# A change to a kernel

A Trainium2 kernel in Tile. Each change is traced through the code before it is run; then its result is given, and at the end why.

## The inputs

From the reference program:

~~~python
kernel_name = 'mk_adj_preln_d2_adj_512_cae5a0'
def setup_inputs(seed: int = 0):
    np.random.seed(seed)
    _w = jnp.asarray
    def _rec_inputs():
        import jax
        import jax.numpy as jnp
        _gk = jax.random.key(seed)
        x = -0.0002928 + 1 * jax.random.normal(jax.random.fold_in(_gk, 1), (4096, 512), jnp.float32)
        _w = (1.0 + jnp.arange(4096, dtype=jnp.float32)) ** -0.5
        _w = _w / _w.mean()
        _pij = jnp.clip(0.000976562 * _w[:, None] * _w[None, :], 0.0, 1.0)
        _a = jax.random.uniform(jax.random.fold_in(_gk, 2), (4096, 4096)) < _pij
        _af = _a.astype(jnp.float32)
        adj = _af
        return x, adj
    x, adj = _rec_inputs()
    def _L0_gnn_setup():
        import jax, jax.numpy as jnp
        import numpy as np
        N = 8192
        D_IN = 512
        D_OUT = 512
        NEG_BIG = -9000000000000000.0
        key = jax.random.key(seed)
        kx, ka, kw, kb, kn, ke = jax.random.split(key, 6)
        x = jax.random.normal(kx, (N, D_IN), dtype=jnp.float32)
        adj = (jax.random.uniform(ka, (N, N)) > 0.9).astype(jnp.float32)
        stdv = 1.0 / np.sqrt(D_OUT)
        weight = jax.random.uniform(kw, (D_IN, D_OUT), minval=-stdv, maxval=stdv, dtype=jnp.float32)
        bias = jax.random.uniform(kb, (D_OUT,), minval=-stdv, maxval=stdv, dtype=jnp.float32)
        node_w = jax.random.uniform(kn, (D_IN, 1), minval=-1.0, maxval=1.0, dtype=jnp.float32)
        stdv_e = 1.0 / np.sqrt(D_IN)
        edge_w = jax.random.uniform(ke, (D_IN, D_IN), minval=-stdv_e, maxval=stdv_e, dtype=jnp.float32)
        return {'x': x, 'adj': adj, 'weight': weight, 'bias': bias, 'node_w': node_w, 'edge_w': edge_w}
    _L0_gnn_all = _L0_gnn_setup()
    _L0_gnn_in = {k: v for k, v in _L0_gnn_all.items() if k in ('weight', 'bias', 'node_w', 'edge_w', )}
    del _L0_gnn_all
    def _L1_gnn_setup():
        import jax, jax.numpy as jnp
        import numpy as np
        N, IN_DIM, H, D = (4096, 512, 8, 64)
        NEG = -1000000000.0
        key = jax.random.key(seed)
        k1, k2, k3, k4, k5, k6 = jax.random.split(key, 6)
        data = jax.random.normal(k1, (N, IN_DIM), dtype=jnp.float32)
        r = jax.random.uniform(k2, (N, N), dtype=jnp.float32)
        connectivity = jnp.where(r < 0.05, 0.0, NEG).astype(jnp.float32)
        lim_w = float(np.sqrt(6.0 / (IN_DIM + H * D)))
        W = jax.random.uniform(k3, (H * D, IN_DIM), jnp.float32, -lim_w, lim_w)
        b = jnp.zeros((H * D,), jnp.float32)
        lim_p = float(np.sqrt(6.0 / (H * D + 1)))
        src_proj = jax.random.uniform(k4, (1, H, D), jnp.float32, -lim_p, lim_p)
        trg_proj = jax.random.uniform(k5, (1, H, D), jnp.float32, -lim_p, lim_p)
        return {'data': data, 'connectivity': connectivity, 'W': W, 'b': b, 'src_proj': src_proj, 'trg_proj': trg_proj}
    _L1_gnn_all = _L1_gnn_setup()
    _L1_gnn_in = {k: v for k, v in _L1_gnn_all.items() if k in ('W', 'b', 'src_proj', 'trg_proj', )}
    del _L1_gnn_all
    return {
        "x": x,
        "adj": adj,
        "L0_gnn_weight": _L0_gnn_in["weight"],
        "L0_gnn_bias": _L0_gnn_in["bias"],
        "L0_gnn_node_w": _L0_gnn_in["node_w"],
        "L0_gnn_edge_w": _L0_gnn_in["edge_w"],
        "L1_gnn_W": _L1_gnn_in["W"],
        "L1_gnn_b": _L1_gnn_in["b"],
        "L1_gnn_src_proj": _L1_gnn_in["src_proj"],
        "L1_gnn_trg_proj": _L1_gnn_in["trg_proj"],
    }
~~~

## The kernel

This version passes the check below.

~~~python
from contextlib import ExitStack
import concourse.bass as bass
import concourse.tile as tile
from concourse import bass_isa, mybir
from concourse._compat import with_exitstack
from concourse.masks import make_identity
FP = mybir.dt.float32
AF = mybir.ActivationFunctionType
ALU = mybir.AluOpType
AX = mybir.AxisListType
PSUM = bass.MemoryType.PSUM
DRAM = bass.MemoryType.DRAM
P = 128
NEG_BIG = -9000000000000000.0
EPS = 1e-5
SLOPE = 0.01
def row_bcast(ap, n, offset=0):
    return bass.AP(tensor=ap.tensor, offset=ap.offset + offset, ap=[[0, P], [1, n]])
@with_exitstack
def kernel_body(
    ctx: ExitStack,
    tc: tile.TileContext,
    x: bass.AP,
    adj: bass.AP,
    adj_t: bass.AP,
    weight: bass.AP,
    bias: bass.AP,
    node_w: bass.AP,
    edge_w: bass.AP,
    w1t: bass.AP,
    b1: bass.AP,
    src_proj: bass.AP,
    trg_proj: bass.AP,
    out: bass.AP,
):
    nc = tc.nc
    N, F = x.shape
    H, D = 8, 64
    HG = 4
    NT = N // P
    KC = F // P
    BL = 512
    NB = N // BL
    TB = BL // P
    const = ctx.enter_context(tc.tile_pool(name="const", bufs=1))
    dram = ctx.enter_context(tc.tile_pool(name="dram", bufs=1, space=DRAM))
    ident = const.tile([P, P], FP, name="ident")
    make_identity(nc, ident)
    eps = const.tile([P, 1], FP, name="eps")
    nc.vector.memset(eps, EPS)
    x1 = dram.tile([N, F], FP, name="x1")
    z_d = dram.tile([H * NT, P], FP, name="z_d")
    def relu_layernorm(h, xt, pool):
        st = pool.tile([P, 6], FP, name="st")
        nc.vector.bn_stats(st, xt)
        mv = pool.tile([P, 2], FP, name="mv")
        nc.vector.bn_aggr(mv, st)
        sd = pool.tile([P, 1], FP, name="sd")
        nc.scalar.activation(sd, mv[:, 1:2], AF.Sqrt, bias=eps)
        rs = pool.tile([P, 1], FP, name="rs")
        nc.vector.reciprocal(rs, sd)
        mr = pool.tile([P, 1], FP, name="mr")
        nc.vector.scalar_tensor_tensor(mr, mv[:, 0:1], -1.0, rs, op0=ALU.mult, op1=ALU.mult)
        nc.scalar.activation(h, xt, AF.Relu, bias=mr, scale=rs)
    e_d = dram.tile([N, N], FP, name="e_d")
    mx_d = dram.tile([NT, P], FP, name="mx_d")
    l0 = ExitStack()
    big = l0.enter_context(tc.tile_pool(name="l0", bufs=1))
    sup = big.tile([P, NT, F], FP, name="sup")
    na = big.tile([P, NT], FP, name="na")
    bias_b = big.tile([P, F], FP, name="bias_b")
    nc.scalar.dma_start(bias_b, row_bcast(bias, F))
    ones = big.tile([P, 1], FP, name="ones")
    nc.vector.memset(ones, 1.0)
    first = ExitStack()
    hep = first.enter_context(tc.tile_pool(name="het", bufs=1))
    he_t = hep.tile([P, KC, N], FP, name="he_t")
    with tc.tile_pool(name="w0", bufs=1) as wp, tc.tile_pool(name="a0", bufs=2) as ap_, tc.tile_pool(
        name="a0s", bufs=4
    ) as sp, tc.tile_pool(name="a0p", bufs=2, space=PSUM) as pp, tc.tile_pool(
        name="a0l", bufs=1, space=PSUM
    ) as lp:
        we = wp.tile([P, KC, F], FP, name="we")
        ws = wp.tile([P, KC, F], FP, name="ws")
        nw = wp.tile([P, KC], FP, name="nw")
        nc.scalar.dma_start(we, edge_w.rearrange("(k p) f -> p k f", p=P))
        nc.scalar.dma_start(ws, weight.rearrange("(k p) f -> p k f", p=P))
        nc.scalar.dma_start(nw, node_w)
        lg = lp.tile([P, NT], FP, name="lg")
        for b in range(NB):
            h_t = ap_.tile([P, KC, BL], FP, name="h_t")
            for j in range(TB):
                t = b * TB + j
                xt = sp.tile([P, F], FP, name="xt")
                nc.sync.dma_start(xt, x[t * P:(t + 1) * P, :])
                h = sp.tile([P, F], FP, name="h", bufs=2)
                relu_layernorm(h, xt, sp)
                pt = pp.tile([P, KC, P], FP, name="pt")
                for k in range(KC):
                    nc.tensor.transpose(pt[:, k, :], h[:, k * P:(k + 1) * P], ident)
                nc.vector.tensor_copy(h_t[:, :, j * P:(j + 1) * P], pt)
            for d in range(KC):
                pe = pp.tile([P, BL], FP, name="pe")
                for k in range(KC):
                    nc.tensor.matmul(pe, we[:, k, d * P:(d + 1) * P], h_t[:, k, :],
                                     start=(k == 0), stop=(k == KC - 1))
                nc.scalar.copy(he_t[:, d, b * BL:(b + 1) * BL], pe)
            for j in range(TB):
                t = b * TB + j
                ps = pp.tile([P, F], FP, name="ps")
                for k in range(KC):
                    nc.tensor.matmul(ps, h_t[:, k, j * P:(j + 1) * P], ws[:, k, :],
                                     start=(k == 0), stop=(k == KC - 1))
                for k in range(KC):
                    nc.tensor.matmul(lg[:, t:t + 1], h_t[:, k, j * P:(j + 1) * P], nw[:, k:k + 1],
                                     start=(k == 0), stop=(k == KC - 1))
                nc.vector.tensor_copy(sup[:, t, :], ps)
        m1 = sp.tile([P, 1], FP, name="m1")
        nc.vector.tensor_reduce(m1, lg, AX.X, ALU.max)
        m2 = sp.tile([P, 1], FP, name="m2")
        nc.gpsimd.partition_all_reduce(m2, m1, P, bass_isa.ReduceOp.max)
        m3 = sp.tile([P, 1], FP, name="m3")
        nc.vector.tensor_scalar(m3, m2, -1.0, None, ALU.mult)
        s1 = sp.tile([P, 1], FP, name="s1")
        nc.scalar.activation(na, lg, AF.Exp, bias=m3, accum_out=s1)
        s2 = sp.tile([P, 1], FP, name="s2")
        nc.gpsimd.partition_all_reduce(s2, s1, P, bass_isa.ReduceOp.add)
        s3 = sp.tile([P, 1], FP, name="s3")
        nc.vector.reciprocal(s3, s2)
        nc.vector.tensor_scalar(na, na, s3, None, ALU.mult)
    with tc.tile_pool(name="mx", bufs=1) as mxp, tc.tile_pool(name="b_a", bufs=6) as adjp, tc.tile_pool(
        name="b_e", bufs=4
    ) as esp, tc.tile_pool(name="b_m", bufs=2) as mkp, tc.tile_pool(name="b_s", bufs=2) as sp, tc.tile_pool(
        name="b_p", bufs=6, space=PSUM
    ) as p_e, tc.tile_pool(name="b_x", bufs=1, space=PSUM) as p_x:
        rm = mxp.tile([P, NT, NB], FP, name="rm")
        acc = mxp.tile([P, N], FP, name="acc")
        for i in range(NB):
            for j in range(i, NB):
                cols = slice(j * BL, (j + 1) * BL)
                for t in range(i * TB, (i + 1) * TB):
                    rows = slice(t * P, (t + 1) * P)
                    ar = adjp.tile([P, BL], FP, name="ar")
                    nc.sync.dma_start(ar, adj[rows, cols])
                    pe = p_e.tile([P, BL], FP, name="pe")
                    for k in range(KC):
                        nc.tensor.matmul(pe, he_t[:, k, rows], he_t[:, k, cols],
                                         start=(k == 0), stop=(k == KC - 1))
                    es = esp.tile([P, BL], FP, name="es")
                    nc.scalar.copy(es, pe)
                    nc.gpsimd.dma_start(e_d[rows, cols], es)
                    mk = mkp.tile([P, BL], FP, name="mk")
                    nc.vector.tensor_scalar(mk, ar, 0.0, NEG_BIG, ALU.is_le, ALU.mult)
                    nc.vector.tensor_tensor_reduce(mk, pe, mk, 1.0, NEG_BIG, ALU.add, ALU.max,
                                                   rm[:, t, j:j + 1])
                    if j > i:
                        ac = adjp.tile([P, BL], FP, name="ac")
                        nc.sync.dma_start(ac, adj_t[rows, cols])
                        mc = mkp.tile([P, BL], FP, name="mc")
                        nc.vector.tensor_scalar(mc, ac, 0.0, NEG_BIG, ALU.is_le, ALU.mult)
                        if t == 0:
                            nc.vector.tensor_tensor(acc[:, cols], pe, mc, ALU.add)
                        else:
                            nc.vector.tensor_tensor(mc, pe, mc, ALU.add)
                            nc.vector.tensor_tensor(acc[:, cols], acc[:, cols], mc, ALU.max)
            mx = sp.tile([P, TB], FP, name="mx")
            nc.vector.tensor_reduce(mx, rm[:, i * TB:(i + 1) * TB, i:NB], AX.X, ALU.max)
            if i > 0:
                pc = p_x.tile([P, TB, P], FP, name="pc")
                for j in range(TB):
                    t = i * TB + j
                    nc.tensor.transpose(pc[:, j, :], acc[:, t * P:(t + 1) * P], ident)
                cm = sp.tile([P, TB], FP, name="cm")
                nc.vector.tensor_reduce(cm, pc, AX.X, ALU.max)
                nc.vector.tensor_tensor(mx, mx, cm, ALU.max)
            pm = p_x.tile([TB, P], FP, name="pm")
            nc.tensor.transpose(pm, mx, ident)
            ms = sp.tile([TB, P], FP, name="ms")
            nc.vector.tensor_copy(ms, pm)
            nc.gpsimd.dma_start(mx_d[i * TB:(i + 1) * TB, :], ms)
    first.close()
    with tc.tile_pool(name="c_e", bufs=9) as etp, tc.tile_pool(name="c_b", bufs=4) as ebp, tc.tile_pool(
        name="c_a", bufs=12
    ) as adjp, tc.tile_pool(name="c_w", bufs=3) as wkp, tc.tile_pool(name="c_t", bufs=3) as atp, tc.tile_pool(
        name="c_m", bufs=2
    ) as mxp, tc.tile_pool(name="c_o", bufs=4) as iop, tc.tile_pool(name="c_s", bufs=2) as sp, tc.tile_pool(
        name="c_p", bufs=1, space=PSUM
    ) as p_o, tc.tile_pool(name="c_q", bufs=3, space=PSUM) as p_t, tc.tile_pool(
        name="c_r", bufs=1, space=PSUM
    ) as p_r, tc.manual_schedule():
        steps = [(b, m) for b in range(NB) for m in range(NT)]
        blk = {}
        src, aj, ex, at = {}, {}, {}, {}
        def rows_of(m):
            return slice(m * P, (m + 1) * P)
        def load(b, m):
            cols = slice(b * BL, (b + 1) * BL)
            if m == 0:
                mb = mxp.tile([P, BL], FP, name="mb")
                nc.gpsimd.dma_start(mb, row_bcast(mx_d, BL, b * BL))
                blk[b] = [mb, None, None, None]
            if m // TB <= b:
                et = etp.tile([P, BL], FP, name="et")
                nc.sync.dma_start(et, e_d[rows_of(m), cols])
                src[b, m] = et
            elif m % TB == 0:
                eb = ebp.tile([P, TB, BL], FP, name="eb")
                nc.sync.dma_start(eb, e_d[cols, m * P:m * P + BL].rearrange("(j p) f -> p j f", p=P))
                for i in range(TB):
                    src[b, m + i] = eb
            a = adjp.tile([P, BL], FP, name="a")
            nc.sync.dma_start(a, adj_t[rows_of(m), cols])
            aj[b, m] = a
        def turn(b, m):
            if m // TB > b:
                eb = src[b, m]
                pt = p_t.tile([P, BL], FP, name="pt")
                q = m % TB * P
                for j in range(TB):
                    nc.tensor.transpose(pt[:, j * P:(j + 1) * P], eb[:, j, q:q + P], ident)
                src[b, m] = pt
        def exps(b, m):
            mk = wkp.tile([P, BL], FP, name="mk")
            nc.vector.tensor_scalar(mk, aj[b, m], 0.0, NEG_BIG, ALU.is_le, ALU.mult)
            d = wkp.tile([P, BL], FP, name="d")
            nc.vector.tensor_tensor(d, src.pop((b, m)), blk[b][0], ALU.subtract)
            nc.vector.tensor_tensor(d, d, mk, ALU.add)
            e = wkp.tile([P, BL], FP, name="ex")
            nc.scalar.activation(e, d, AF.Exp)
            ex[b, m] = e
        def weigh(b, m):
            e = ex[b, m]
            w = atp.tile([P, BL], FP, name="at")
            nc.vector.tensor_tensor(w, e, aj.pop((b, m)), ALU.mult)
            at[b, m] = w
            if m == 0:
                return
            if m == 1:
                racc = mxp.tile([P, BL], FP, name="racc")
                blk[b][1] = racc
                nc.gpsimd.tensor_tensor(racc, ex.pop((b, 0)), e, ALU.add)
            else:
                racc = blk[b][1]
                nc.gpsimd.tensor_tensor(racc, racc, e, ALU.add)
            del ex[b, m]
        def gather(b, m):
            if m == 0:
                blk[b][2] = [p_o.tile([P, F], FP, name=f"po{j}") for j in range(TB)]
                blk[b][3] = []
                for j in range(TB):
                    xt = iop.tile([P, F], FP, name="xt")
                    nc.sync.dma_start(xt, x[rows_of(b * TB + j), :])
                    nc.gpsimd.tensor_tensor(xt, xt, bias_b, ALU.add)
                    blk[b][3].append(xt)
            mb, racc, po, xts = blk[b]
            last = m == NT - 1
            if last:
                rs = p_r.tile([P, TB], FP, name="rs")
                for j in range(TB):
                    nc.tensor.matmul(rs[:, j:j + 1], racc[:, j * P:(j + 1) * P], ones, start=True, stop=True)
                sc = sp.tile([P, TB], FP, name="sc")
                nc.vector.reciprocal(sc, rs)
                nc.vector.tensor_tensor(sc, sc, na[:, b * TB:(b + 1) * TB], ALU.mult)
            w = at.pop((b, m))
            for j in range(TB):
                nc.tensor.matmul(po[j], w[:, j * P:(j + 1) * P], sup[:, m, :], start=(m == 0), stop=last)
            if last:
                for j in range(TB):
                    ot = iop.tile([P, F], FP, name="ot")
                    nc.vector.scalar_tensor_tensor(ot, po[j], sc[:, j:j + 1], xts[j],
                                                   op0=ALU.mult, op1=ALU.add)
                    nc.gpsimd.dma_start(x1[rows_of(b * TB + j), :], ot)
        stages = ((load, 8), (turn, 3), (exps, 2), (weigh, 1), (gather, 0))
        for s in range(-8, len(steps)):
            for f, ahead in stages:
                if 0 <= s + ahead < len(steps):
                    f(*steps[s + ahead])
    l0.close()
    l1 = ctx.enter_context(tc.tile_pool(name="l1", bufs=1))
    va = l1.tile([P, NT, H, D], FP, name="va")
    g_m = l1.tile([P, H, NT], FP, name="g_m")
    d_m = l1.tile([P, H, NT], FP, name="d_m")
    gd_m = l1.tile([P, H, NT], FP, name="gd_m")
    ngd_m = l1.tile([P, H, NT], FP, name="ngd_m")
    ones = l1.tile([P, 1], FP, name="ones")
    nc.vector.memset(ones, 1.0)
    with tc.tile_pool(name="w1", bufs=1) as wp, tc.tile_pool(name="a1", bufs=3) as sp, tc.tile_pool(
        name="a1p", bufs=3, space=PSUM
    ) as pp:
        w1 = wp.tile([P, KC, F], FP, name="w1")
        nc.scalar.dma_start(w1, w1t.rearrange("(k p) f -> p k f", p=P))
        b1_b = wp.tile([P, F], FP, name="b1_b")
        nc.scalar.dma_start(b1_b, row_bcast(b1, F))
        sp_b = wp.tile([P, F], FP, name="sp_b")
        nc.scalar.dma_start(sp_b, row_bcast(src_proj, F))
        tp_b = wp.tile([P, F], FP, name="tp_b")
        nc.scalar.dma_start(tp_b, row_bcast(trg_proj, F))
        s_n = wp.tile([P, H, NT], FP, name="s_n")
        t_m = wp.tile([P, H, NT], FP, name="t_m")
        def heads(ap):
            return ap.rearrange("p (h d) -> p h d", h=H)
        for t in range(NT):
            xt = sp.tile([P, F], FP, name="xt", bufs=4)
            nc.sync.dma_start(xt, x1[t * P:(t + 1) * P, :])
            h = sp.tile([P, F], FP, name="h")
            relu_layernorm(h, xt, sp)
            pt = pp.tile([P, KC, P], FP, name="pt")
            for k in range(KC):
                nc.tensor.transpose(pt[:, k, :], h[:, k * P:(k + 1) * P], ident)
            h_t = sp.tile([P, KC, P], FP, name="h_t")
            nc.scalar.copy(h_t, pt)
            pd = pp.tile([P, F], FP, name="pd")
            for k in range(KC):
                nc.tensor.matmul(pd, h_t[:, k, :], w1[:, k, :], start=(k == 0), stop=(k == KC - 1))
            v = va[:, t, :, :]
            nc.vector.tensor_tensor(v, heads(pd), heads(b1_b), ALU.add)
            for prj, dst in ((sp_b, s_n), (tp_b, t_m)):
                pr = sp.tile([P, H, D], FP, name="pr")
                nc.gpsimd.tensor_tensor(pr, v, heads(prj), ALU.mult)
                nc.vector.tensor_reduce(dst[:, :, t], pr, AX.X, ALU.add)
        tm1 = wp.tile([P, H], FP, name="tm1")
        nc.vector.tensor_reduce(tm1, t_m, AX.X, ALU.max)
        tmx = wp.tile([P, H], FP, name="tmx")
        nc.gpsimd.partition_all_reduce(tmx, tm1, P, bass_isa.ReduceOp.max)
        tmx_b = tmx.unsqueeze(2).to_broadcast([P, H, NT])
        nc.vector.tensor_tensor(s_n, s_n, tmx_b, ALU.add)
        nc.vector.tensor_scalar(s_n, s_n, 0.0, None, ALU.max)
        nc.scalar.activation(s_n, s_n, AF.Exp, scale=-(1.0 - SLOPE))
        nc.vector.tensor_tensor(t_m, t_m, tmx_b, ALU.subtract)
        nc.scalar.activation(g_m, t_m, AF.Exp, scale=1.0 - SLOPE)
        nc.scalar.activation(d_m, t_m, AF.Exp, scale=SLOPE)
        nc.vector.tensor_tensor(gd_m, g_m, d_m, ALU.mult)
        nc.vector.tensor_scalar(ngd_m, gd_m, -1.0, None, ALU.mult)
        s_f = s_n.rearrange("p h t -> p (h t)")
        for c in range(H * NT // P):
            pz = pp.tile([P, KC, P], FP, name="pt")
            nc.tensor.transpose(pz[:, 0, :], s_f[:, c * P:(c + 1) * P], ident)
            zs = sp.tile([P, P], FP, name="zs")
            nc.vector.tensor_copy(zs, pz[:, 0, :])
            nc.sync.dma_start(z_d[c * P:(c + 1) * P, :], zs)
        for t in range(NT):
            for g in range(0, H, HG):
                v = va[:, t, g + 1:g + HG, :]
                dt_ = d_m[:, g + 1:g + HG, t:t + 1]
                nc.vector.tensor_tensor(v, v, dt_.to_broadcast([P, HG - 1, D]), ALU.mult)
    WL = 1024
    HV = WL // BL
    WT = WL // P
    with tc.tile_pool(name="e", bufs=5) as ep, tc.tile_pool(name="z", bufs=2) as zp, tc.tile_pool(
        name="rl", bufs=2
    ) as rlp, tc.tile_pool(name="p", bufs=8) as prp, tc.tile_pool(name="ac", bufs=2) as acp, tc.tile_pool(
        name="io1", bufs=1
    ) as iop, tc.tile_pool(name="os", bufs=1) as osp, tc.tile_pool(name="s1", bufs=2) as sp, tc.tile_pool(
        name="p_v", bufs=1, space=PSUM
    ) as p_v, tc.tile_pool(name="p_t1", bufs=1, space=PSUM) as p_t, tc.manual_schedule():
        groups = [(b, g) for b in range(N // WL) for g in range(H // HG)]
        steps = [(i, m) for i in range(len(groups)) for m in range(NT)]
        zs_, ex, rl, pr, acc, pv, late = {}, {}, {}, {}, {}, {}, {}
        def load(i, m):
            b, g = groups[i]
            e = ep.tile([P, WL], FP, name="e")
            nc.sync.dma_start(e, adj_t[m * P:(m + 1) * P, b * WL:(b + 1) * WL])
            ex[i, m] = e
            if m == 0:
                z = zp.tile([P, HG, WL], FP, name="z")
                nc.gpsimd.dma_start(z, bass.AP(
                    tensor=z_d.tensor, offset=z_d.offset + g * HG * N + b * WL,
                    ap=[[0, P], [N, HG], [1, WL]]))
                zs_[i] = z
        def exps(i, m):
            g = groups[i][1]
            e = ex[i, m]
            nc.scalar.activation(e, e, AF.Exp)
            h = g * HG
            r = rlp.tile([P, WL], FP, name="rl")
            nc.scalar.activation(r, zs_[i][:, 0, :], AF.Relu,
                                 bias=ngd_m[:, h, m:m + 1], scale=d_m[:, h, m:m + 1])
            rl[i, m] = r
        def weigh(i, m):
            g = groups[i][1]
            e = ex.pop((i, m))
            for k in range(HG):
                h = g * HG + k
                w = prp.tile([P, WL], FP, name="pr")
                if k < 1:
                    nc.vector.scalar_tensor_tensor(w, rl.pop((i, m)), gd_m[:, h, m:m + 1], e,
                                                   op0=ALU.add, op1=ALU.mult)
                    if m == 0:
                        acc[i] = acp.tile([P, WL], FP, name="acc")
                    elif m == 1:
                        nc.vector.tensor_tensor(acc[i], pr[i, 0, k], w, ALU.add)
                    else:
                        nc.vector.tensor_tensor(acc[i], acc[i], w, ALU.add)
                else:
                    nc.vector.scalar_tensor_tensor(w, zs_[i][:, k, :], g_m[:, h, m:m + 1], e,
                                                   op0=ALU.max, op1=ALU.mult)
                pr[i, m, k] = w
        def gather(i, m):
            b, g = groups[i]
            if m == 0:
                pv[i] = ([[p_v.tile([P, BL], FP, name=f"pv{c}{q}") for q in range(HV)] for c in range(2)],
                         [p_v.tile([P, BL], FP, name=f"dn{q}") for q in range(HV + 1)])
            v, dn = pv[i]
            flags = dict(start=(m == 0), stop=(m == NT - 1))
            for c in range(2):
                for q in range(HV):
                    for k in (2 * c, 2 * c + 1):
                        r = slice(k % 2 * D, k % 2 * D + D)
                        nc.tensor.matmul(v[c][q][r, :], va[:, m, g * HG + k, :],
                                         pr[i, m, k][:, q * BL:(q + 1) * BL], **flags)
            for q in range(HV):
                for k in (2, 3):
                    r = slice(k % 2 * D, k % 2 * D + D)
                    d = d_m[:, g * HG + k, m:m + 1]
                    nc.tensor.matmul(dn[q][r, :], d.to_broadcast([P, D]),
                                     pr[i, m, k][:, q * BL:(q + 1) * BL], **flags)
            for q in range(HV):
                d = d_m[:, g * HG + 1, m:m + 1]
                nc.tensor.matmul(dn[HV][q * D:(q + 1) * D, :], d.to_broadcast([P, D]),
                                 pr[i, m, 1][:, q * BL:(q + 1) * BL], **flags)
            for k in range(HG):
                pr.pop((i, m - 1, k), None)
            if m == NT - 1:
                os_ = [osp.tile([P, WL], FP, name=f"os{c}") for c in range(3)]
                for c in range(3):
                    for q in range(HV):
                        nc.scalar.copy(os_[c][:, q * BL:(q + 1) * BL], (v[c] if c < 2 else dn)[q])
                od = osp.tile([P, BL], FP, name="od")
                nc.scalar.copy(od, dn[HV])
                late[i] = os_ + [od]
        def finish(i):
            b, g = groups[i]
            os_ = late.pop(i)
            rows = slice(b * WL, (b + 1) * WL)
            cols = slice(g * HG * D, (g + 1) * HG * D)
            y = iop.tile([P, WT, HG, D], FP, name="y")
            nc.gpsimd.dma_start(y, x1[rows, cols].rearrange("(j p) (h d) -> p j h d", p=P, h=HG))
            rd = sp.tile([P, WT, HG], FP, name="rd")
            ps = p_t.tile([P, WT], FP, name="pt")
            for j in range(WT):
                nc.tensor.matmul(ps[:, j:j + 1], acc[i][:, j * P:(j + 1) * P], ones, start=True, stop=True)
            nc.vector.reciprocal(rd[:, :, 0], ps)
            yield
            pt = p_t.tile([P, WT // HV, P], FP, name="pt")
            for q in range(WT // HV):
                nc.tensor.transpose(pt[:, q, :], os_[3][:, q * P:(q + 1) * P], ident)
            nc.vector.reciprocal(rd[:, :, 1].rearrange("p (k q) -> p q k", k=HV),
                                 pt.rearrange("p q (k d) -> p q k d", k=HV)[:, :, :, 0])
            yield
            for j in range(0, WT, 4):
                pt = p_t.tile([P, 4, P], FP, name="pt")
                for q in range(4):
                    nc.tensor.transpose(pt[:, q, :], os_[2][:, (j + q) * P:(j + q + 1) * P], ident)
                nc.vector.reciprocal(rd[:, j:j + 4, 2:4],
                                     pt.rearrange("p q (k d) -> p q k d", k=2)[:, :, :, 0])
                yield
            for j in range(0, WT, 2):
                pt = p_t.tile([P, 2, HG, D], FP, name="pt")
                for q in range(2):
                    for c in range(2):
                        nc.tensor.transpose(pt[:, q, 2 * c:2 * c + 2, :].rearrange("p k d -> p (k d)"),
                                            os_[c][:, (j + q) * P:(j + q + 1) * P], ident)
                o = sp.tile([P, 2, HG, D], FP, name="o")
                nc.vector.tensor_tensor(o, pt, rd[:, j:j + 2, :].unsqueeze(3).to_broadcast([P, 2, HG, D]),
                                        ALU.mult)
                nc.vector.tensor_tensor(y[:, j:j + 2], y[:, j:j + 2], o, ALU.add)
                if j + 2 < WT:
                    yield
            nc.gpsimd.dma_start(out[rows, cols].rearrange("(j p) (h d) -> p j h d", p=P, h=HG), y)
        stages = ((load, 4), (exps, 2), (weigh, 1), (gather, 0))
        for s in range(-4, len(steps)):
            for f, ahead in stages:
                if 0 <= s + ahead < len(steps):
                    f(*steps[s + ahead])
            if s > NT and s % NT == 1:
                ending = finish(s // NT - 1)
            if s > NT and s % NT >= 1:
                next(ending, None)
        for _ in finish(len(groups) - 1):
            pass
def kernel(**inputs):
    import numpy as np
    import concourse.bacc as bacc
    from concourse.bass_utils import run_bass_kernel_spmd
    def c(a):
        return np.ascontiguousarray(a)
    g = {k: np.asarray(v) for k, v in inputs.items()}
    arrays = {
        "x": c(g["x"]),
        "adj": c(g["adj"]),
        "adj_t": c(g["adj"].T),
        "weight": c(g["L0_gnn_weight"]),
        "bias": c(g["L0_gnn_bias"]),
        "node_w": c(g["L0_gnn_node_w"].reshape(-1, P).T),
        "edge_w": c(g["L0_gnn_edge_w"]),
        "w1t": c(g["L1_gnn_W"].T),
        "b1": c(g["L1_gnn_b"]),
        "src_proj": c(g["L1_gnn_src_proj"].reshape(-1)),
        "trg_proj": c(g["L1_gnn_trg_proj"].reshape(-1)),
    }
    arrays = {f"in_{k}_dram": v for k, v in arrays.items()}
    nc = bacc.Bacc("TRN2", target_bir_lowering=False, num_devices=1)
    args = [nc.dram_tensor(k, v.shape, mybir.dt.from_np(v.dtype), kind="ExternalInput").ap()
            for k, v in arrays.items()]
    args.append(nc.dram_tensor("out_0_dram", g["x"].shape, FP, kind="ExternalOutput").ap())
    with tile.TileContext(nc) as tc:
        kernel_body(tc, *args)
    r = run_bass_kernel_spmd(nc, [arrays], core_ids=[0])
    return r.results[0]["out_0_dram"]
~~~

## The check

Each version is built for the chip and then run in the instruction-level simulator with its race detector on. The run must end, and the outputs must be finite and agree with the reference within bounds. A version can fail by a data race, a semaphore race, a deadlock, NaN or inf, wrong values, a read of memory that it has not written, or a refusal by the build. The simulator fills memory that was never written with NaN and refuses most reads of bytes that still belong to an earlier tile. Tile gives a tile its slot at its first write; tiles of one tag take their slots in the order in which the code first writes them, while other ready work may be reordered; a deadlock over slots is found when the kernel is built. The race detector takes semaphore waits and drains, with what follows from them, as order. Queue order serves between TensorE's matmuls and transposes, except in the row-tile case below; on another engine it does not order a compute instruction's write after an earlier compute instruction's read, whatever the distance. It also counts as data races, when nothing orders them, two engines on one PSUM bank and 32-partition quadrant, reads included; two matmuls from different row tiles of one tiling mode into one bank and quadrant; and two Pool instructions in which different Q7 cores both read or both write the same 16 partitions, the cores being counted from each operand's start partition. A wait on an engine's compute instruction covers its earlier compute instructions. Most reads of SBUF or PSUM bytes last written under another tensor's name are refused, padding included.

## Change 1, to the kernel above

~~~diff
--- before.py
+++ after.py
@@ -247,6 +247,7 @@
             if m == 0:
                 blk[b][2] = [p_o.tile([P, F], FP, name=f"po{j}") for j in range(TB)]
                 blk[b][3] = []
+            if m == TB * 2:
                 for j in range(TB):
                     xt = iop.tile([P, F], FP, name="xt")
                     nc.sync.dma_start(xt, x[rows_of(b * TB + j), :])
@@ -258,23 +259,34 @@
                 rs = p_r.tile([P, TB], FP, name="rs")
                 for j in range(TB):
                     nc.tensor.matmul(rs[:, j:j + 1], racc[:, j * P:(j + 1) * P], ones, start=True, stop=True)
-                sc = sp.tile([P, TB], FP, name="sc")
-                nc.vector.reciprocal(sc, rs)
-                nc.vector.tensor_tensor(sc, sc, na[:, b * TB:(b + 1) * TB], ALU.mult)
             w = at.pop((b, m))
             for j in range(TB):
                 nc.tensor.matmul(po[j], w[:, j * P:(j + 1) * P], sup[:, m, :], start=(m == 0), stop=last)
             if last:
                 for j in range(TB):
-                    ot = iop.tile([P, F], FP, name="ot")
-                    nc.vector.scalar_tensor_tensor(ot, po[j], sc[:, j:j + 1], xts[j],
-                                                   op0=ALU.mult, op1=ALU.add)
-                    nc.gpsimd.dma_start(x1[rows_of(b * TB + j), :], ot)
+                    oc = iop.tile([P, F], FP, name="oc")
+                    nc.scalar.copy(oc, po[j])
+                    left.append((b * TB + j, oc, rs if j == 0 else None, xts[j]))
+        left, scale = [], {}
+        def finish():
+            t, oc, rs, xt = left.pop(0)
+            b, j = divmod(t, TB)
+            if j == 0:
+                sc = sp.tile([P, TB], FP, name="sc")
+                nc.vector.reciprocal(sc, rs)
+                nc.vector.tensor_tensor(sc, sc, na[:, b * TB:(b + 1) * TB], ALU.mult)
+                scale[b] = sc
+            nc.vector.scalar_tensor_tensor(oc, oc, scale[b][:, j:j + 1], xt, op0=ALU.mult, op1=ALU.add)
+            nc.gpsimd.dma_start(x1[rows_of(t), :], oc)
         stages = ((load, 8), (turn, 3), (exps, 2), (weigh, 1), (gather, 0))
         for s in range(-8, len(steps)):
             for f, ahead in stages:
                 if 0 <= s + ahead < len(steps):
                     f(*steps[s + ahead])
+                if f is weigh and left and s % NT > 1:
+                    finish()
+        while left:
+            finish()
     l0.close()
     l1 = ctx.enter_context(tc.tile_pool(name="l1", bufs=1))
     va = l1.tile([P, NT, H, D], FP, name="va")
~~~

### Trace

1. The diff, hunk by hunk.
- Hunk 1: the `xt` load and the Pool add of `bias_b` move from `m == 0` to `m == TB * 2`, which is 8. Touches tag `xt` of `iop` (bufs=4) and the list `blk[b][3]`.
- Hunk 2a: the `sc` reciprocal and multiply leave `gather`. Touches `rs` (`p_r`, bufs=1, PSUM), `sc` (`sp`, bufs=2), `na`.
- Hunk 2b: at `last`, ScalarE copies `po[j]` into a new tag `oc` of `iop`, replacing tag `ot`; entries go on `left`.
- Hunk 2c: `finish()` builds `sc` when `j == 0`, computes in place in `oc`, and stores to `x1` from the Pool queue.
- Hunk 2d: `finish()` runs after `weigh` when `s % NT > 1`; a final `while left` drains the list.

2. Numbers. NT = 32, NB = 8, TB = 4, 256 steps. `gather(b, m)` runs at s = 32b + m. `gather(0, 31)` at s = 31 appends four entries, t = 0..3. In trip s = 31 the `finish` test comes after `weigh`, before `gather`, so `left` is still empty. At s = 32 and 33, `s % NT` is 0 and 1: no call. At s = 34, 35, 36, 37 one call each, t = 0, 1, 2, 3. Block 3 appends at s = 127 and finishes at 130..133. Block 6 appends at 223 and finishes at 226..229. Block 7 appends at s = 255; the loop ends and `while left` runs t = 28..31. At negative s, `left` is empty. All 32 row tiles of `x1` are stored once.

3. Python names. `left` is bound by `left, scale = [], {}` before the stage loop first calls `gather`. `mb, racc, po, xts = blk[b]` unpacks four items at every m; `xts` is the empty list until m = 8 and is indexed only under `if last`, when it holds four tiles. `divmod(t, TB)` inverts `b * TB + j`. `rs` is read only for `j == 0`, the entry that carries it. `scale[b]` is set by that entry, which pops first. The later `def finish(i)` rebinds the name after this block has ended.

4. Tag `xt`, four slots. Block 0 fills all four at s = 8. Readers are the `finish` calls at s = 34..37. Block 1 first writes at s = 40. Does a load on the sync queue wait on a slot whose release comes later in the code? The last reader is written at s = 37, before 40, so each wait points backwards; at the old `m == 0` (s = 32) it would not have. `if m == TB * 2:` closes it. Block 7 loads at s = 232, after the finishes at 226..229.

5. Tag `oc`, four slots. Written by `nc.scalar.copy(oc, po[j])` at s = 31, whole [128, 512]; read and rewritten by VectorE at s = 34..37; read by the store. The next four writes come at s = 63, long after those stores are issued, and Tile releases a tile only after all accessors. The store depends on the VectorE op alone, which depends on `oc`, `sc` and `xt`, all written earlier in the code. No cycle forms. No byte of `oc` is read before the copy writes it.

6. `rs`, one slot. Four matmuls at s = 31 write columns 0..3, each `start=True, stop=True`. The Trainium skill, "PSUM — Partial Sum Buffer", states that a first matmul clears the written-bits of the bank and not the data, so columns written earlier survive. The sole reader is `nc.vector.reciprocal(sc, rs)` at s = 34. The next `rs` is first written at s = 63, so its slot wait points back to s = 34. The bank holds nothing else, since a PSUM tile is padded to a bank. For block 7 the read follows in the drain loop inside the `with`. The delay changes no value.

7. Banks `po0..po3`, one slot each. The reader changes from VectorE to ScalarE. Do two engines meet on one bank? Each `po[j]` is [128, 512] fp32, 2 KiB, a full bank; the copy reads it after the `stop=last` matmul through Tile's read-after-write wait. At s = 32 `gather(1, 0)` makes new tiles and their `start=True` matmuls need the old slots, released after the copies of s = 31. VectorE no longer touches these banks; its PSUM reads are `pt` and `rs`, other banks. ScalarE may read PSUM. The count is unchanged: 4 + 3 + 1 = 8 banks.

8. Neighbours on ScalarE. In trip 31 the order is the Exp of `exps(1, 1)`, then four copies, then the Exp of `exps(1, 2)` in trip 32. The copies wait on TensorE matmuls of `gather(0, 31)`, which need `at[0, 31]` from `weigh` at s = 30 and `racc`, finished by Pool at s = 30. TensorE instructions ahead of them include `turn(1, 2)` at s = 31, which issues nothing because 2 // 4 is not above 1. For any trip with transposes, the `pt` slot is freed by an `exps` written earlier. Every wait runs to earlier code, so in-order queues cannot lock.

9. Neighbours on Pool. The store at s = 34 sits after the `racc` add of `weigh(1, 3)` and waits on VectorE, whose pending work needs nothing later from Pool. The `xt` add at s = 40 waits on its DMA and follows the `racc` add of `weigh(1, 9)`; the two touch different tiles, and all operands start at partition 0 with 128 partitions, so each Q7 core keeps its own 16 partitions. `racc` has two slots; block 1's is written at s = 32 and block 0's is last read at s = 31.

10. `sc`, two slots: written at s = 34, read through s = 37; the tile reusing that slot comes at s = 98. The chain reciprocal, multiply, pointer scalar is a same-engine read-after-write. The Trainium skill, "VectorE: DVE Perf Modes", warns that a per-partition scalar written by the previous VectorE op is read stale without a semaphore. These are ordinary accesses to pool tiles, which Tile tracks and guards with waits; the diff adds no critical section.

11. Legality and arithmetic. `scalar_tensor_tensor(oc, oc, scale[b][:, j:j + 1], xt, ...)` has two SBUF inputs and a scalar, all starting at partition 0; output equals input 0 exactly, element for element. The result is `po * sc + (x + bias)`, as before, in fp32; the copy is fp32 to fp32. `na` lives until `l0.close()`, after the drain. SBUF is unchanged: `oc` takes the 4 × 2 KiB that `ot` took. Layer 1 reads `x1`, a DRAM tile whose stores Tile tracks.

12. Weighing. No fault was followed to a failure. The riskiest new access is the reload of the four `xt` slots while the previous block's finishes are deferred; `if m == TB * 2:` places it at s = 40, after the last reader at s = 37. Next is the deferred read of the single `rs` slot, closed by s = 34 preceding s = 63. The forecast is a pass.

Verdict before the run: it passes the check (chance of passing: 90 in 100).

### Result

The version passed the check. It also gave the right result on a Trainium2 chip.

## Why change 1 passed

A near version deadlocked:

~~~text
DeadlockException: Deadlock detected!
Tile ex_4833 (needed by I-4834, InstActivation from kernel.py::229) is waiting for a slot of tag 'ex' (without tag= or offset=, a tile's tag is its name) of pool 'c_w' (bufs=3); all of that tag's slots are held by ex_4763, ex_4796, ex_4812.
Tile xt_4779 (needed by I-4780, InstDMACopy from kernel.py::252) is waiting for a slot of tag 'xt' (without tag= or offset=, a tile's tag is its name) of pool 'c_o' (bufs=4); all of that tag's slots are held by xt_4068, xt_4071, xt_4773, xt_4776.
If the tiles on a line above must be live at the same time, raise bufs= for their tag or give some of them another tag.
[cut]
~~~

From that version to this one:

~~~diff
--- before.py
+++ after.py
@@ -248,4 +248,5 @@
                 blk[b][2] = [p_o.tile([P, F], FP, name=f"po{j}") for j in range(TB)]
                 blk[b][3] = []
+            if m == TB * 2:
                 for j in range(TB):
                     xt = iop.tile([P, F], FP, name="xt")
~~~

The fragile place is tag `xt` of `c_o` (bufs=4). The change defers its readers to `finish()`, at s = 34..37 for block 0. The deciding rule comes from the code and the message: a first write needs a free slot, so it must not block a queue that the releasing reader depends on. `if m == TB * 2:` puts block 1's loads at s = 40, after the last reader, so every slot wait points to earlier code.

Without that line the loads and their Pool adds of `bias_b` stand at s = 32. The likely cycle, since the message names the tiles but not the queue edges:
- Pool stops at an `xt` add, so the later `racc` adds, which free `ex` slots, cannot run.
- Three `ex` tiles fill `c_w` (bufs=3), and I-4834, the Exp, waits for `ex_4833`.
- The finishes at s = 34 and 35 still run and free two slots. The one at s = 36 sits on VectorE behind a `weigh` that needs that Exp.

This matches the message: `xt_4068` and `xt_4071` are likely the two unread old tiles, `xt_4773` and `xt_4776` the two new ones, and `xt_4779` is the third load, waiting. A deadlock found at the build gives no program. The passing version was also right on the chip.

The trace in hindsight. The forecast was right. Step 4 decided it: last reader at s = 37, reload at s = 40, and `if m == TB * 2:` named as the closing line. The near version confirms its remark on `m == 0`. It looked only at the sync queue; the cycle likely closes through the Pool add and tag `ex`, which step 4 did not follow. Steps 8 and 9 assumed code order per engine under `tc.manual_schedule()`, and steps 7, 10 and 11 assumed Tile's waits; neither implementation is printed. The pass shows that no fault came of these in this version, nor of the deferred read of `rs` in step 6; it does not show the order that Tile emitted. Other values of `m` for the reload: not run.

To carry over. When the reader of a pooled tile is deferred into later loop trips, list per tag the trip of the last deferred read and the trip of the next first write, and check that the write comes later or that the tag has spare slots. Follow every instruction that consumes the waiting write as well, since it can block its engine's queue and hold slots of another tag.
